# Building the constant guard rows of the attention key operands on chip instead of loading them from DRAM

A Trainium2 kernel in raw Bass, reviewed for correctness before it was run.

## The reference

~~~python
import numpy as np
import jax
import jax.numpy as jnp
def _softmax(x, axis=-1):
    return jax.nn.softmax(x, axis=axis)
def _gelu(x):
    return jax.nn.gelu(x, approximate=True)
def _silu(x):
    return jax.nn.silu(x)
def _sigmoid(x):
    return jax.nn.sigmoid(x)
def _layernorm(x, axis=-1, eps=1e-05):
    m = jnp.mean(x, axis=axis, keepdims=True)
    v = jnp.var(x, axis=axis, keepdims=True)
    return (x - m) / jnp.sqrt(v + eps)
def _scatter_add(tgt, idx, src, axis=0):
    return tgt.at[idx].add(src)
def _segment_sum(src, seg, n):
    return jax.ops.segment_sum(src, seg, n)
kernel_name = 'mk_seq_postln_d2_jaxref_r4_b70db3'
def setup_inputs(seed: int=0):
    np.random.seed(seed)
    _w = jnp.asarray
    def _L0_attn_setup():
        import jax, jax.numpy as jnp
        import numpy as np
        E = 256
        H = 16
        HD = E // H
        MAX_REL = 20
        key = jax.random.key(seed)
        ks = jax.random.split(key, 12)
        B, S = (4, 256)
        def lin_w(k):
            return jax.random.normal(k, (E, E), dtype=jnp.float32) * (1.0 / np.sqrt(E))
        return {'hidden_states': jax.random.normal(ks[0], (B, S, E), dtype=jnp.float32), 'Wq': lin_w(ks[1]), 'bq': jnp.zeros((E,), jnp.float32), 'Wk': lin_w(ks[2]), 'bk': jnp.zeros((E,), jnp.float32), 'Wv': lin_w(ks[3]), 'bv': jnp.zeros((E,), jnp.float32), 'Wo': lin_w(ks[4]), 'bo': jnp.zeros((E,), jnp.float32), 'rel_k': jax.random.uniform(ks[5], (2 * MAX_REL + 1, HD), jnp.float32, -0.24, 0.24), 'rel_v': jax.random.uniform(ks[6], (2 * MAX_REL + 1, HD), jnp.float32, -0.24, 0.24)}
    _L0_attn_in = _L0_attn_setup()
    def _L0_ffn_setup():
        import jax, jax.numpy as jnp
        import numpy as np
        B, S, H, R, F, E, K = (4, 512, 256, 64, 1024, 8, 2)
        key = jax.random.key(seed)
        k = jax.random.split(key, 7)
        s = 0.02
        return {'x': jax.random.normal(k[0], (B, S, H), dtype=jnp.float32), 'router_w': jax.random.normal(k[1], (H, E), dtype=jnp.float32) * s, 'router_b': jnp.zeros((E,), dtype=jnp.float32), 'w1': jax.random.normal(k[2], (E, H, R), dtype=jnp.float32) * s, 'w2': jax.random.normal(k[3], (E, R, F), dtype=jnp.float32) * s, 'lin2_w': jax.random.normal(k[4], (F, H), dtype=jnp.float32) * s, 'lin2_b': jnp.zeros((H,), dtype=jnp.float32)}
    _L0_ffn_in = _L0_ffn_setup()
    def _L1_attn_setup():
        import jax, jax.numpy as jnp
        import numpy as np
        DIM = 256
        HEADS = 16
        DIM_HEAD = 64
        INNER = HEADS * DIM_HEAD
        EPS = 1e-06
        def elu_feature_map(t):
            return jnp.where(t > 0, t + 1.0, jnp.exp(t))
        key = jax.random.key(seed)
        k1, k2, k3, k4 = jax.random.split(key, 4)
        B, N = (4, 2048)
        x = jax.random.normal(k1, (B, N, DIM), dtype=jnp.float32)
        s_in = 1.0 / np.sqrt(DIM)
        s_out = 1.0 / np.sqrt(INNER)
        Wqkv = jax.random.uniform(k2, (DIM, 3 * INNER), dtype=jnp.float32, minval=-s_in, maxval=s_in)
        Wout = jax.random.uniform(k3, (INNER, DIM), dtype=jnp.float32, minval=-s_out, maxval=s_out)
        bout = jax.random.uniform(k4, (DIM,), dtype=jnp.float32, minval=-s_out, maxval=s_out)
        return {'x': x, 'Wqkv': Wqkv, 'Wout': Wout, 'bout': bout}
    _L1_attn_in = _L1_attn_setup()
    def _L1_ffn_setup():
        import jax, jax.numpy as jnp
        import numpy as np
        D, H, O, E, K = (256, 512, 256, 8, 2)
        B, S = (4, 256)
        key = jax.random.key(seed)
        ks = jax.random.split(key, 8)
        scale = 0.02
        return {'hidden_states': jax.random.normal(ks[0], (B, S, D), jnp.float32), 'router_w': jax.random.normal(ks[1], (E, D), jnp.float32) * scale, 'sg': jax.random.normal(ks[2], (H, D), jnp.float32) * scale, 'su': jax.random.normal(ks[3], (H, D), jnp.float32) * scale, 'sd': jax.random.normal(ks[4], (O, H), jnp.float32) * scale, 'eg': jax.random.normal(ks[5], (E, H, D), jnp.float32) * scale, 'eu': jax.random.normal(ks[6], (E, H, D), jnp.float32) * scale, 'ed': jax.random.normal(ks[7], (E, O, H), jnp.float32) * scale}
    _L1_ffn_in = _L1_ffn_setup()
    _d = {'L0_attn_hidden_states': _L0_attn_in['hidden_states'], 'L0_attn_Wq': _L0_attn_in['Wq'], 'L0_attn_bq': _L0_attn_in['bq'], 'L0_attn_Wk': _L0_attn_in['Wk'], 'L0_attn_bk': _L0_attn_in['bk'], 'L0_attn_Wv': _L0_attn_in['Wv'], 'L0_attn_bv': _L0_attn_in['bv'], 'L0_attn_Wo': _L0_attn_in['Wo'], 'L0_attn_bo': _L0_attn_in['bo'], 'L0_attn_rel_k': _L0_attn_in['rel_k'], 'L0_attn_rel_v': _L0_attn_in['rel_v'], 'L0_ffn_router_w': _L0_ffn_in['router_w'], 'L0_ffn_router_b': _L0_ffn_in['router_b'], 'L0_ffn_w1': _L0_ffn_in['w1'], 'L0_ffn_w2': _L0_ffn_in['w2'], 'L0_ffn_lin2_w': _L0_ffn_in['lin2_w'], 'L0_ffn_lin2_b': _L0_ffn_in['lin2_b'], 'L1_attn_Wqkv': _L1_attn_in['Wqkv'], 'L1_attn_Wout': _L1_attn_in['Wout'], 'L1_attn_bout': _L1_attn_in['bout'], 'L1_ffn_router_w': _L1_ffn_in['router_w'], 'L1_ffn_sg': _L1_ffn_in['sg'], 'L1_ffn_su': _L1_ffn_in['su'], 'L1_ffn_sd': _L1_ffn_in['sd'], 'L1_ffn_eg': _L1_ffn_in['eg'], 'L1_ffn_eu': _L1_ffn_in['eu'], 'L1_ffn_ed': _L1_ffn_in['ed']}
    _x0 = _d['L0_attn_hidden_states']
    _d['L0_attn_hidden_states'] = jax.random.normal(jax.random.fold_in(jax.random.key(seed), 1), (2, 2048, 256), dtype=_x0.dtype)
    del _x0
    return _d
def reference(L0_attn_hidden_states, L0_attn_Wq, L0_attn_bq, L0_attn_Wk, L0_attn_bk, L0_attn_Wv, L0_attn_bv, L0_attn_Wo, L0_attn_bo, L0_attn_rel_k, L0_attn_rel_v, L0_ffn_router_w, L0_ffn_router_b, L0_ffn_w1, L0_ffn_w2, L0_ffn_lin2_w, L0_ffn_lin2_b, L1_attn_Wqkv, L1_attn_Wout, L1_attn_bout, L1_ffn_router_w, L1_ffn_sg, L1_ffn_su, L1_ffn_sd, L1_ffn_eg, L1_ffn_eu, L1_ffn_ed):
    def _L0_attn_ref(hidden_states, Wq, bq, Wk, bk, Wv, bv, Wo, bo, rel_k, rel_v):
        import jax, jax.numpy as jnp
        import numpy as np
        E = 256
        H = 16
        HD = E // H
        MAX_REL = 20
        B, S, _ = hidden_states.shape
        scale = jnp.sqrt(jnp.float32(HD))
        def proj(W, b):
            return (hidden_states @ W.T + b).reshape(B, S, H, HD).transpose(0, 2, 1, 3)
        q = proj(Wq, bq)
        k = proj(Wk, bk)
        v = proj(Wv, bv)
        pos = jnp.arange(S)
        idx = jnp.clip(pos[None, :] - pos[:, None], -MAX_REL, MAX_REL) + MAX_REL
        rk2 = rel_k[idx]
        rv2 = rel_v[idx]
        attn1 = jnp.einsum('bhqd,bhkd->bhqk', q, k)
        attn2 = jnp.einsum('bhqd,qkd->bhqk', q, rk2)
        attn = jax.nn.softmax((attn1 + attn2) / scale, axis=-1)
        w1 = jnp.einsum('bhqk,bhkd->bhqd', attn, v)
        w2 = jnp.einsum('bhqk,qkd->bhqd', attn, rv2)
        x = (w1 + w2).transpose(0, 2, 1, 3).reshape(B, S, E)
        out = x @ Wo.T + bo
        return out
    def _L0_ffn_ref(x, router_w, router_b, w1, w2, lin2_w, lin2_b):
        import jax, jax.numpy as jnp
        import numpy as np
        B, S, H, R, F, E, K = (4, 512, 256, 64, 1024, 8, 2)
        logits = jnp.einsum('bsh,he->bse', x, router_w) + router_b
        routing_weights = jax.nn.softmax(logits, axis=-1)
        _, topk_idx = jax.lax.top_k(routing_weights, K)
        mask = jnp.sum(jax.nn.one_hot(topk_idx, E, dtype=x.dtype), axis=-2)
        mw = routing_weights * mask
        t = jnp.einsum('bsh,ehr->bser', x, w1)
        t = t * mw[..., None]
        mixed = jnp.einsum('bser,erf->bsf', t, w2)
        h = jax.nn.gelu(mixed, approximate=False)
        out = jnp.einsum('bsf,fh->bsh', h, lin2_w) + lin2_b
        return out
    def _L1_attn_ref(x, Wqkv, Wout, bout):
        import jax, jax.numpy as jnp
        import numpy as np
        DIM = 256
        HEADS = 16
        DIM_HEAD = 64
        INNER = HEADS * DIM_HEAD
        EPS = 1e-06
        def elu_feature_map(t):
            return jnp.where(t > 0, t + 1.0, jnp.exp(t))
        B, N, D = x.shape
        qkv = x @ Wqkv
        q, k, v = jnp.split(qkv, 3, axis=-1)
        resh = lambda t: t.reshape(B, N, HEADS, DIM_HEAD).transpose(0, 2, 1, 3)
        q, k, v = (resh(q), resh(k), resh(v))
        q = elu_feature_map(q)
        k = elu_feature_map(k)
        kv = jnp.einsum('bhnd,bhnf->bhdf', k, v)
        k_sum = k.sum(axis=-2)
        qkv_out = jnp.einsum('bhnd,bhdf->bhnf', q, kv)
        q_k_sum = jnp.einsum('bhnd,bhd->bhn', q, k_sum)
        out = qkv_out / (q_k_sum[..., None] + EPS)
        out = out.transpose(0, 2, 1, 3).reshape(B, N, INNER)
        return out @ Wout + bout
    def _L1_ffn_ref(hidden_states, router_w, sg, su, sd, eg, eu, ed):
        import jax, jax.numpy as jnp
        import numpy as np
        D, H, O, E, K = (256, 512, 256, 8, 2)
        B, S = (4, 256)
        b, s, d = hidden_states.shape
        shared_out = jnp.einsum('bsh,oh->bso', jax.nn.silu(jnp.einsum('bsd,hd->bsh', hidden_states, sg)) * jnp.einsum('bsd,hd->bsh', hidden_states, su), sd)
        flat = hidden_states.reshape(-1, d)
        T = flat.shape[0]
        logits = flat @ router_w.T
        probs = jax.nn.softmax(logits.astype(jnp.float32), axis=-1)
        topk_w, topk_idx = jax.lax.top_k(probs, K)
        topk_w = topk_w / jnp.sum(topk_w, axis=-1, keepdims=True)
        topk_w = topk_w.astype(hidden_states.dtype)
        combine = jnp.zeros((T, probs.shape[-1]), hidden_states.dtype)
        combine = combine.at[jnp.arange(T)[:, None], topk_idx].add(topk_w)
        gate = jnp.einsum('td,ehd->teh', flat, eg)
        up = jnp.einsum('td,ehd->teh', flat, eu)
        eout = jnp.einsum('teh,eoh->teo', jax.nn.silu(gate) * up, ed)
        routed = jnp.einsum('teo,te->to', eout, combine)
        return shared_out + routed.reshape(b, s, -1)
    x = L0_attn_hidden_states
    x = _layernorm(x + _L0_attn_ref(x, L0_attn_Wq, L0_attn_bq, L0_attn_Wk, L0_attn_bk, L0_attn_Wv, L0_attn_bv, L0_attn_Wo, L0_attn_bo, L0_attn_rel_k, L0_attn_rel_v), axis=-1)
    x = _layernorm(x + _L0_ffn_ref(x, L0_ffn_router_w, L0_ffn_router_b, L0_ffn_w1, L0_ffn_w2, L0_ffn_lin2_w, L0_ffn_lin2_b), axis=-1)
    x = _layernorm(x + _L1_attn_ref(x, L1_attn_Wqkv, L1_attn_Wout, L1_attn_bout), axis=-1)
    x = _layernorm(x + _L1_ffn_ref(x, L1_ffn_router_w, L1_ffn_sg, L1_ffn_su, L1_ffn_sd, L1_ffn_eg, L1_ffn_eu, L1_ffn_ed), axis=-1)
    return x
_drawn_inputs = setup_inputs
def setup_inputs(seed=0):
    import zlib
    import numpy as np
    out = dict(_drawn_inputs(seed))
    spreads = {'L0_attn_bq': (0.0, 0.8),
     'L0_attn_bk': (0.0, 2.0),
     'L0_attn_bv': (0.0, 0.1),
     'L0_attn_bo': (0.0, 0.1),
     'L0_ffn_router_b': (0.0, 0.8),
     'L0_ffn_lin2_b': (0.0, 0.1)}
    factors = {'L0_attn_rel_k': 7.449,
     'L0_ffn_router_w': 8.0,
     'L0_ffn_w1': 8.0,
     'L0_ffn_w2': 8.0,
     'L0_ffn_lin2_w': 8.0,
     'L1_attn_bout': 3.344,
     'L1_ffn_router_w': 3.818,
     'L1_ffn_eg': 3.368,
     'L1_ffn_eu': 3.334,
     'L1_ffn_ed': 3.331,
     'L1_ffn_sg': 3.012,
     'L1_ffn_su': 2.938,
     'L1_ffn_sd': 2.962}
    for name, (base, spread) in spreads.items():
        noise = np.random.default_rng([zlib.crc32(name.encode()), seed]).standard_normal(out[name].shape)
        drawn = base * np.exp(spread * noise) if base else spread * noise
        out[name] = jnp.asarray(drawn.astype(out[name].dtype))
    for name, factor in factors.items():
        out[name] = (out[name] * factor).astype(out[name].dtype)
    return out
~~~

## The kernel before

This version passed the check below.

Parts that the change does not touch are left out, as marked.

~~~python
from contextlib import ExitStack
import numpy as np
import concourse.bass as bass
from concourse import mybir
F32 = mybir.dt.float32
F32R = mybir.dt.float32r
BF16 = mybir.dt.bfloat16
ALU = mybir.AluOpType
ACT = mybir.ActivationFunctionType
AX = mybir.AxisListType
RMAX = bass.bass_isa.ReduceOp.max
P = 128
B, S, E = 2, 2048, 256
T = B * S
H, HD = 16, 16
REL = 20
NREL = 2 * REL + 1
EK2 = E // P
CH = 512
NCH = T // CH
CPB = S // CH
KT = S // P
PAD = REL - 1
W = P + 2 * PAD
HALF = 1024
NH = B * H
NHP = NH + 4
VC = 50
EPS = 1e-5
def semaphores(nc, ctx, stage):
# ... lines 31 to 34 left out
    def sem(name):
        mine.append(nc.alloc_semaphore(name=f"{stage}_{name}"))
# ... lines 37 to 39 left out
def project_qkv(nc, t, scratch):
    qs, kh, kl, vs = scratch
    with ExitStack() as ctx:
        sb = lambda n, s, d: ctx.enter_context(nc.sbuf_tensor("qkv_" + n, s, d))
        ps = lambda n, s: ctx.enter_context(nc.psum_tensor("qkv_" + n, s, F32))
# ... lines 45 to 68 left out
        NU = len(units)
        NUB = NU * CPB
# ... lines 71 to 78 left out
        with nc.Block() as block:
            @block.sync
            def _(sp):
# ... lines 82 to 84 left out
                with sp.Fori(0, B) as b:
                    for c in range(CPB):
# ... lines 87 to 90 left out
                        sp.dma_start(xc[c % 2][:], t["xt"].rearrange("(k p) n -> p k n", p=P)[
                            :, :, bass.ds(b * S + c * CH, CH)]).then_inc(x_in[c % 2], 16)
                        for s, (_, _, dst, e) in enumerate(units):
                            sp.wait_ge(p3_rdy, b * NUB + c * NU + s + 1)
                            sp.dma_start(dst.rearrange("a r n -> r a n")[
# ... lines 96 to 109 left out
            def _(pe):
                pe.wait_ge(w_in, 48)
                with pe.Fori(0, B) as b:
                    for c in range(CPB):
                        x = xc[c % 2]
                        pe.wait_ge(x_in[c % 2], b * 32 + 16 * (c // 2) + 16)
                        pe.wait_ge(p1_rdy, b * NUB + c * NU)
                        for a, (w, e) in enumerate(((0, 0), (0, 1), (1, 0), (1, 1))):
                            for k in range(EK2):
                                mm = nc.tensor.matmul(acc[a][:], wts[:, w, k, e * P:(e + 1) * P], x[:, k, :],
# ... lines 120 to 128 left out
            def _(act):
                act.wait_ge(prep, 6)
                with act.Fori(0, B) as b:
                    for c in range(CPB):
                        for s, (a, key, _, _) in enumerate(units):
                            n = c * NU + s
                            act.wait_ge(qk_mm, b * 4 * CPB + 4 * c + a + 1)
# ... lines 136 to 193 left out
NPT = 6
KS = NPT * HD
Q_PARTS, K_PARTS = (0, 0, 0, 1, 1, 2), (0, 1, 2, 0, 1, 0)
TAB = P + W - 1
HEADS = 4
STEPS = 2 * KT
WI = 32
GUARD_LAG = 7
GUARD = KS
# ... lines 203 to 211 left out
BAND_ITEMS = [(w, min(w + WI, W)) for w in range(0, W, WI)]
CENTRE_ITEMS = [(w, w + WI) for w in range(PAD, PAD + P, WI)]
SIDE_ITEMS = [(0, PAD), (PAD + P, W)]
# ... lines 215 to 232 left out
def attention(nc, t, scratch, outs):
# ... lines 234 to 236 left out
    with ExitStack() as ctx:
        sb = lambda n, s, d: ctx.enter_context(nc.sbuf_tensor("att_" + n, s, d))
        sem = semaphores(nc, ctx, "att")
        ktab = [sb(f"ktab{l}", [KS, TAB], BF16) for l in range(2)]
        vtab = sb("vtab", [P, W, 3 * HD], BF16)
        with ExitStack() as tctx:
            tb = lambda n, s, d: tctx.enter_context(nc.sbuf_tensor("tab_" + n, s, d))
            tsem = semaphores(nc, tctx, "tab")
            rk, rkb, msk = tb("rk", [KS, TAB], F32), tb("rkb", [KS, 2], F32), tb("msk", [KS, 3], F32)
            kf, kr = tb("kf", [KS, TAB], F32), tb("kr", [KS, TAB], F32)
            kp = [tb(f"kp{i}", [KS, TAB], BF16) for i in range(3)]
            rv, rvb = tb("rv", [P, W, HD], F32), tb("rvb", [P, 2, HD], F32)
            vf, vr = tb("vf", [P, W, HD], F32), tb("vr", [P, W, HD], F32)
            tin, step = tsem("in"), tsem("step")
            with nc.Block() as block:
# ... lines 252 to 256 left out
                def _(dve):
                    dve.wait_ge(tin, 80)
                    n = 0
                    for l in range(2):
# ... lines 261 to 271 left out
                        nc.vector.tensor_scalar(kf[:], kp[0][:], msk[:, 0:1], None, ALU.mult).then_inc(step, 1)
                        dve.wait_ge(step, n + 6)
                        nc.vector.scalar_tensor_tensor(out=kr[:], in0=kp[1][:], scalar=msk[:, 1:2], in1=kf[:],
                                                       op0=ALU.mult, op1=ALU.add).then_inc(step, 1)
                        dve.wait_ge(step, n + 7)
                        nc.vector.scalar_tensor_tensor(out=ktab[l][:], in0=kp[2][:], scalar=msk[:, 2:3], in1=kr[:],
                                                       op0=ALU.mult, op1=ALU.add).then_inc(step, 1)
                        n += 8
                    for l, (a, b) in enumerate(((0, PAD), (PAD, W))):
                        nc.vector.tensor_tensor(vf[:, a:b, :], rv[:, a:b, :],
                                                rvb[:, l:l + 1, :].to_broadcast([P, b - a, HD]),
                                                ALU.subtract).then_inc(step, 1)
                    n += 2
                    dve.wait_ge(step, n)
                    nc.vector.tensor_copy(vtab[:, :, 0:HD], vf[:]).then_inc(step, 1)
                    dve.wait_ge(step, n + 1)
                    nc.vector.tensor_tensor(vr[:], vf[:], vtab[:, :, 0:HD], ALU.subtract).then_inc(step, 1)
                    dve.wait_ge(step, n + 2)
                    nc.vector.tensor_copy(vtab[:, :, HD:2 * HD], vr[:]).then_inc(step, 1)
                    dve.wait_ge(step, n + 3)
                    nc.vector.tensor_tensor(vtab[:, :, 2 * HD:3 * HD], vr[:], vtab[:, :, HD:2 * HD],
                                            ALU.subtract).then_inc(step, 1)
                    dve.wait_ge(step, n + 4)
        q = [sb(f"q{u}", [P, S], BF16) for u in range(HEADS)]
        k = [[sb(f"k{l}{u}", [P, S], BF16) for u in range(HEADS)] for l in range(2)]
        v = [sb(f"v{i}", [P, 2, KT * VC], BF16) for i in range(2)]
        qband = sb("qband", [KS, 2, S + 2 * PAD], BF16)
        band = [sb(f"band{i}", [P, W * 2 * KT], F32) for i in range(2)]
        pwin = [sb(f"pwin{i}", [P, 2, KT, W], BF16) for i in range(2)]
        prob = [sb(f"prob{i}", [P, HALF], F32) for i in range(4)]
        low = [sb(f"low{i}", [P, HALF], BF16) for i in range(4)]
        kmax = [sb(f"kmax{i}", [P, HALF], F32) for i in range(2)]
        allmax = sb("allmax", [P, HALF], F32)
        ghi = sb("ghi", [1, HALF], BF16)
        glo = sb("glo", [1, HALF], BF16)
        oev = [sb(f"oev{i}", [VC - 1, HALF], F32) for i in range(2)]
        rel = sb("rel", [3 * HD, 2, S], F32)
        score = [ctx.enter_context(nc.psum_tensor(f"score{i}", [P, HALF], F32)) for i in range(2)]
        shared = ctx.enter_context(nc.psum_tensor("shared", [P, HALF], F32))
        oacc = ctx.enter_context(nc.psum_tensor("oacc", [P, HALF], F32))
        zeroed = sem("zeroed")
        ones_in = sem("ones_in")
        stack_in = [sem(f"stack_in{u}") for u in range(HEADS)]
        v_in = [sem(f"v_in{i}") for i in range(2)]
        qband_in = sem("qband_in")
        score_rdy, band_added, exp_done = sem("score_rdy"), sem("band_added"), sem("exp_done")
        low_dve, low_pool, win_hi, win_lo = sem("low_dve"), sem("low_pool"), sem("win_hi"), sem("win_lo")
        pv_done, o_read = sem("pv_done"), sem("o_read")
        sh_rdy, sh_dve, sh_act = sem("sh_rdy"), sem("sh_dve"), sem("sh_act")
        add_max = sem("add_max")
        all_max, ghi_rdy, glo_rdy = sem("all_max"), sem("ghi_rdy"), sem("glo_rdy")
        guard_in = [sem(f"guard_in{i}") for i in range(2)]
        o_out = [sem(f"o_out{i}") for i in range(2)]
        rel_out = sem("rel_out")
        plan = attention_plan()
        NS = len(plan)
        NW = sum(window(s // KT, s % KT) is not None for s in range(STEPS))
        NLP = sum(s % 5 in (1, 3) for s in range(NS))
        def pool_low(s):
            return s % 5 in (1, 3)
        def uses(items):
            return np.array([len(items), sum(i[0] in ("max", "side") for i in items),
                             sum(i[0] in ("band", "centre") for i in items)])
        ahead = [("band", i) for i in range(len(BAND_ITEMS))] + [("max", s // KT, s % KT) for s in range(STEPS)]
        before = [int(x) for x in uses(ahead)]
        each = [int(x) for x in uses([i for st in plan for i in st[3] + st[5]])]
        def load_stack(sp, u, head_row):
            for stack, src, parts in ((q[u], qs, Q_PARTS), (k[0][u], kh, K_PARTS), (k[1][u], kl, K_PARTS)):
                for r, p in enumerate(parts):
                    sp.dma_start(stack[r * HD:(r + 1) * HD, :], src[p, head_row, :]).then_inc(stack_in[u], 16)
        def load_qband(sp, rows):
            for hd in range(2):
                for r, p in enumerate(Q_PARTS):
                    sp.dma_start(qband[r * HD:(r + 1) * HD, hd, PAD:PAD + S], qs[p, rows[hd], :]).then_inc(qband_in, 16)
        STACK_INC, QBAND_INC = 18 * 16, 12 * 16
        with nc.Block() as block:
            @block.sync
            def _(sp):
                for l in range(2):
                    for u in range(HEADS):
                        sp.dma_start(k[l][u][KS:P, :], t["guard_ones"]).then_inc(ones_in, 16)
                sp.wait_ge(zeroed, 2)
                load_qband(sp, [slice(0, HD), slice(HD, 2 * HD)])
                for u in range(HEADS):
                    load_stack(sp, u, slice(u * HD, (u + 1) * HD))
                    if u < 2:
                        sp.dma_start(v[u][:], vs[u].rearrange("l p c -> p l c")).then_inc(v_in[u], 16)
                def guard(half, seen, j, count):
                    sp.wait_ge(glo_rdy, seen)
                    nxt = count % HEADS
                    sp.dma_start(q[nxt][GUARD:GUARD + 1, half * HALF:(half + 1) * HALF], ghi[:]).then_inc(guard_in[half], 16)
                    sp.dma_start(q[nxt][GUARD + 1:GUARD + 2, half * HALF:(half + 1) * HALF], glo[:]).then_inc(guard_in[half], 16)
                sp.wait_ge(zeroed, HEADS + 4)
                guard(0, 1, None, 0)
                guard(1, 2, None, 0)
                sp.wait_ge(sh_rdy, len(BAND_ITEMS))
                load_qband(sp, [slice(2 * HD, 3 * HD), slice(3 * HD, 4 * HD)])
                with sp.Fori(0, NH // HEADS) as j:
                    for f, (u, half, kt, items, values, after) in enumerate(plan):
                        if kt == KT - 1:
                            guard(half, j * 2 * HEADS + 2 + 2 * u + half + 1, j, u + 1)
                        for g in values:
                            gu, ghalf, gkt = plan[g][:3]
                            if gkt == KT - 1:
                                n_half = 2 * gu + ghalf + 1
                                sp.wait_ge(o_read, j * 2 * HEADS + n_half)
                                for p in range(3):
                                    sp.dma_start(os_[p, bass.ds(j * HEADS * HD + gu * HD, HD), ghalf * HALF:(ghalf + 1) * HALF],
                                                 oev[ghalf][p * HD:(p + 1) * HD, :]).then_inc(o_out[ghalf], 16)
                                sp.dma_start(den[bass.ds(j * HEADS + gu, 1), ghalf * HALF:(ghalf + 1) * HALF],
                                             oev[ghalf][3 * HD:3 * HD + 1, :]).then_inc(o_out[ghalf], 16)
                                if ghalf == 1:
                                    sp.wait_ge(pv_done, j * NS + g + 1)
                                    load_stack(sp, gu, bass.ds(j * HEADS * HD + (gu + HEADS) * HD, HD))
                                    sp.dma_start(v[gu % 2][:], vs.rearrange("h l p c -> p h l c")[
                                        :, bass.ds(j * HEADS + gu + 2, 1)]).then_inc(v_in[gu % 2], 16)
                        if u % 2 == 0 and half == 1 and kt == KT - 1:
                            done = sum(len(st[3]) + len(st[5]) for st in plan[:f + 1])
                            sp.wait_ge(sh_rdy, j * each[0] + before[0] + done)
                            rows = j * HEADS * HD + (u + 4) * HD
                            load_qband(sp, [bass.ds(rows, HD), bass.ds(rows + HD, HD)])
                        if after:
                            done = sum(i[0] in ("max", "side") for st in plan[:f + 1] for i in st[3] + st[5])
                            sp.wait_ge(sh_dve, j * each[1] + before[1] + done)
                            for hd in range(2):
                                for p in range(3):
                                    sp.dma_start(os2[p, bass.ds(j * HEADS * HD + (u - 1 + hd) * HD, HD), :],
                                                 rel[p * HD:(p + 1) * HD, hd, :]).then_inc(rel_out, 16)
                for i in range(2):
                    sp.wait_ge(o_out[i], 64 * NH)
                    sp.wait_ge(v_in[i], 16 * (1 + NH // 2))
                    sp.wait_ge(guard_in[i], 32 * (NH + 1))
                for u in range(HEADS):
                    sp.wait_ge(stack_in[u], STACK_INC * (1 + NH // HEADS))
                sp.wait_ge(qband_in, QBAND_INC * (2 + NH // 2))
                sp.wait_ge(rel_out, 96 * NH // 2)
            def scores_of(out, u, half, kt, rows):
                for a, b, early in segments(half, kt):
                    mm = nc.tensor.matmul(out[:, a - half * HALF:b - half * HALF],
                                          k[early][u][0:rows, kt * P:(kt + 1) * P], q[u][0:rows, a:b],
                                          start=True, stop=True)
                return mm
            def band_products(item):
                w0, w1 = BAND_ITEMS[item]
                for w in range(w0, w1):
                    mm = nc.tensor.matmul(
                        shared[:, (w - w0) * 2 * KT:(w - w0 + 1) * 2 * KT].rearrange("p (h t) -> p h t", h=2),
                        ktab[0 if w < PAD else 1][:, W - 1 - w:W - 1 - w + P],
                        qband[:, :, w:w + (KT - 1) * P + 1:P], start=True, stop=True)
                return mm
            def value_band_products(w0, w1):
                for w in range(w0, w1):
                    for i in range(2):
                        mm = nc.tensor.matmul(
                            shared[0:3 * HD, (w - w0) * 2 * KT:(w - w0 + 1) * 2 * KT].rearrange("p (h t) -> p h t", h=2),
                            vtab[:, w, :], pwin[i][:, :, :, w], start=(i == 0), stop=(i == 1))
                return mm
            @block.tensor
            def _(pe):
                pe.wait_ge(zeroed, HEADS + 4)
                pe.wait_ge(ones_in, 16 * 2 * HEADS)
                pe.wait_ge(qband_in, QBAND_INC)
                n, nd, na = 0, 0, 0
                for item in ahead:
                    if item[0] == "band":
                        if n:
                            pe.wait_ge(sh_act, na)
                        band_products(item[1]).then_inc(sh_rdy, 1)
                        na += 1
                    else:
                        if nd == 0:
                            pe.wait_ge(sh_act, na)
                            pe.wait_ge(stack_in[0], STACK_INC)
                        else:
                            pe.wait_ge(sh_dve, nd)
                        scores_of(shared, 0, item[1], item[2], KS).then_inc(sh_rdy, 1)
                        nd += 1
                    n += 1
                with pe.Fori(0, NH // HEADS) as j:
                    def scores(f):
                        u, half, kt = plan[f][:3]
                        if kt == 0:
                            pe.wait_ge(guard_in[half], j * 32 * HEADS + 32 * (u + 1))
                        pe.wait_ge(exp_done, j * NS + max(f - 1, 0))
                        scores_of(score[f % 2], u, half, kt, P).then_inc(score_rdy, 1)
                    last = ("dve", 0)
                    cnt = {"dve": 0, "act": 0}
                    nw = 0
                    scores(0)
                    for f, (u, half, kt, items, values, after) in enumerate(plan):
                        if f + 1 < NS:
                            scores(f + 1)
                        nw += window(half, kt) is not None
                        def use(item):
                            nonlocal last
                            if last[0] == "dve":
                                pe.wait_ge(sh_dve, j * each[1] + before[1] + last[1])
                            else:
                                pe.wait_ge(sh_act, j * each[2] + before[2] + last[1])
                            if item[0] == "max":
                                nxt = (u + 1) % HEADS
                                if item[1:] == (0, 0):
                                    pe.wait_ge(stack_in[nxt], j * STACK_INC + (STACK_INC * 2 if nxt == 0 else STACK_INC))
                                mm = scores_of(shared, nxt, item[1], item[2], KS)
                            elif item[0] == "band":
                                if item[1] == 0:
# ... lines 478 to 490 left out
                        for g in values:
# ... lines 492 to 499 left out
                            segs = segments(ghalf, gkt)
                            for n, (a, b, early) in enumerate(segs):
                                a, b = a - ghalf * HALF, b - ghalf * HALF
                                vv = v[gu % 2][:, early, gkt * VC:gkt * VC + VC - 1]
# ... lines 504 to 512 left out
            def _(act):
# ... lines 514 to 527 left out
                with act.Fori(0, NH // HEADS) as j:
# ... lines 529 to 548 left out
                    late, guards = [], []
                    for f, (u, half, kt, items, values, after) in enumerate(plan):
                        if window(half, kt) is not None:
                            nwin += 1
# ... lines 553 to 596 left out
            def _(pool):
                nc.gpsimd.memset(qband[:, :, 0:PAD], 0.0).then_inc(zeroed, 1)
                nc.gpsimd.memset(qband[:, :, PAD + S:S + 2 * PAD], 0.0).then_inc(zeroed, 1)
                for u in range(HEADS):
                    nc.gpsimd.memset(q[u][KS:P, :], 0.0).then_inc(zeroed, 1)
                for i in range(2):
                    pool.wait_ge(zeroed, HEADS + 2 + i)
# ... lines 604 to 621 left out
                with pool.Fori(0, NH // HEADS) as j:
                    nz = 0
                    def low_part(f):
                        pool.wait_ge(all_max, j * 2 * HEADS + 2 + (f - 1) // KT if f else j * 2 * HEADS + 2)
                        pool.wait_ge(exp_done, j * NS + f + 1)
                        pool.wait_ge(pv_done, j * NS + max(f - 3, 0))
                        nc.gpsimd.tensor_tensor(low[f % 4][:], prob[f % 4][:],
                                                prob[f % 4][:].bitcast(BF16)[:, 1::2],
                                                ALU.subtract).then_inc(low_pool, 1)
                    for f, (u, half, kt, items, values, after) in enumerate(plan):
                        if pool_low(f):
                            low_part(f)
                        nz += 1
                        if kt == KT - 1:
                            all_reduce(2 + 2 * u + half, nz, j, f)
                        nz += sum(i[0] == "side" for i in after)
            @block.vector
            def _(dve):
                def band_of(pair, hd, kt, w0, w1):
                    return band[pair][:].rearrange("p (w h t) -> p w h t", h=2, t=KT)[:, w0:w1, hd, kt]
                def max_item(half, kt, pair, hd, z, m, am, j=None):
                    at = (lambda base, n: n) if j is None else (lambda base, n: j * base[0] + base[1] + n)
                    dve.wait_ge(sh_rdy, at((each[0], before[0]), z + 1))
                    win = window(half, kt)
                    if win is not None:
                        q0, q1, w0 = win
                        o = shared[:, q0 - half * HALF:q1 - half * HALF]
                        nc.vector.tensor_tensor(o, o, band_of(pair, hd, kt, w0, w0 + q1 - q0), ALU.add).then_inc(add_max, 1)
                        dve.wait_ge(add_max, at((HEADS * NW, NW), am + 1))
                    if kt == 0:
                        if j is not None:
                            dve.wait_ge(all_max, m[1])
                        nc.vector.tensor_copy(kmax[half][:], shared[:]).then_inc(sh_dve, 1)
                    else:
                        dve.wait_ge(sh_dve, at((each[1], before[1]), m[0]))
                        nc.vector.tensor_tensor(kmax[half][:], kmax[half][:], shared[:], ALU.max).then_inc(sh_dve, 1)
                def guard_low(n, j=None):
                    dve.wait_ge(ghi_rdy, n + 1 if j is None else j * 2 * HEADS + n + 1)
                    if j is not None:
                        dve.wait_ge(guard_in[(n - 1) % 2], j * 32 * HEADS + 32 * ((n - 1) // 2 + 1))
                    elif n:
                        dve.wait_ge(guard_in[0], 32)
                    nc.vector.scalar_tensor_tensor(out=glo[:], in0=allmax[0:1, :], scalar=-1.0, in1=ghi[:],
                                                   op0=ALU.mult, op1=ALU.subtract).then_inc(glo_rdy, 1)
                dve.wait_ge(sh_act, len(BAND_ITEMS))
                am = 0
                for s in range(STEPS):
                    max_item(s // KT, s % KT, 0, 0, len(BAND_ITEMS) + s, (s, 0), am)
                    am += window(s // KT, s % KT) is not None
                    if s == KT + 8:
                        guard_low(0)
                guard_low(1)
                dve.wait_ge(zeroed, HEADS + 4)
                with dve.Fori(0, NH // HEADS) as j:
                    nz, nd, na, am, ba, nlow, nwl = 0, 0, 0, 0, 0, 0, 0
                    guards = []
                    def add_band(f):
                        nonlocal ba
                        u, half, kt = plan[f][:3]
                        win = window(half, kt)
                        if win is None:
                            return
                        q0, q1, w0 = win
                        dve.wait_ge(score_rdy, j * NS + f + 1)
                        o = score[f % 2][:, q0 - half * HALF:q1 - half * HALF]
                        nc.vector.tensor_tensor(o, o, band_of(u // 2, u % 2, kt, w0, w0 + q1 - q0),
                                                ALU.add).then_inc(band_added, 1)
                    def low_part(f):
                        nonlocal nwl
                        u, half, kt = plan[f][:3]
                        dve.wait_ge(exp_done, j * NS + f + 1)
                        dve.wait_ge(pv_done, j * NS + max(f - 3, 0))
                        if not pool_low(f):
                            nc.vector.tensor_tensor(low[f % 4][:], prob[f % 4][:],
                                                    prob[f % 4][:].bitcast(BF16)[:, 1::2],
                                                    ALU.subtract).then_inc(low_dve, 1)
                        win = window(half, kt)
                        if win is not None:
                            if nwl % (2 * NW) == 0:
                                zs = sum(len(st[3]) + len(st[5]) for st in plan[:2 * STEPS * (u // 2)])
                                dve.wait_ge(sh_rdy, j * each[0] + before[0] + zs)
                            a, b, w0 = win[0] - half * HALF, win[1] - half * HALF, win[2]
                            nc.vector.tensor_tensor(pwin[1][:, u % 2, kt, w0:w0 + b - a], prob[f % 4][:, a:b],
                                                    prob[f % 4][:].bitcast(BF16)[:, 2 * a + 1:2 * b:2],
                                                    ALU.subtract).then_inc(win_lo, 1)
                            nwl += 1
                    add_band(0)
                    for f, (u, half, kt, items, values, after) in enumerate(plan):
                        if f + 1 < NS:
                            add_band(f + 1)
# ... lines 712 to 753 left out
class Names:
# ... lines 755 to 757 left out
    def sb(self, name, shape, dtype=F32):
        return self.ctx.enter_context(self.nc.sbuf_tensor(f"{self.stage}_{name}", shape, dtype))
    def ps(self, name, shape):
        return self.ctx.enter_context(self.nc.psum_tensor(f"{self.stage}_{name}", shape, F32))
def project_attention(nc, t, outs, x):
    os_, os2, den = outs
    with ExitStack() as ctx:
# ... lines 765 to 775 left out
        ND = 2 * (2 + 8) + 1
        with nc.Block() as block:
            @block.sync
            def _(sp):
                sp.dma_start(w[:], t["wo"].rearrange("(k p) n -> p k n", p=P)).then_inc(w_in, 16)
                sp.dma_start(bo[:], t["bo"]).then_inc(w_in, 16)
                with sp.Fori(0, B) as b:
                    for c in range(CPB):
# ... lines 784 to 788 left out
                        for e in range(EK2):
                            rows = bass.ds(b * E + e * P, P)
                            for i, src in enumerate((os_, os2)):
                                sp.dma_start(parts[c % 2][:, e, 3 * i:3 * i + 3, :],
                                             src.rearrange("a r n -> r a n")[rows, :, cols]).then_inc(s, 16)
# ... lines 794 to 896 left out
NEXP = 8
TILES = T // P
def route(nc, stage, t, x, weight, normalise):
    with ExitStack() as ctx:
# ... lines 901 to 913 left out
        with nc.Block() as block:
# ... lines 915 to 919 left out
            ND = 5 + 2 * 4 + 5 + (4 if normalise else 1)
# ... lines 921 to 983 left out
def load_split(nc, stage, jobs):
    with ExitStack() as ctx:
        m = Names(nc, ctx, stage)
        size = max(int(np.prod(hi.shape[1:])) for _, hi, _ in jobs)
        raw = [m.sb(f"raw{i}", [P, size]) for i in range(2)]
        ins = [m.sem(f"in{i}") for i in range(2)]
        hi_rdy, lo_rdy = m.sem("hi"), m.sem("lo")
        def view(n):
            hi = jobs[n][1]
            return raw[n % 2][:, 0:int(np.prod(hi.shape[1:]))].rearrange("p (k n) -> p k n", k=hi.shape[1])
        with nc.Block() as block:
            @block.sync
            def _(sp):
                for n, (src, _, _) in enumerate(jobs):
                    if n >= 2:
                        sp.wait_ge(lo_rdy, n - 1)
                    sp.dma_start(view(n), src).then_inc(ins[n % 2], 16)
            @block.scalar
            def _(act):
                for n, (_, hi, _) in enumerate(jobs):
                    act.wait_ge(ins[n % 2], 16 * (n // 2 + 1))
                    nc.scalar.activation(hi[:], view(n), ACT.Copy).then_inc(hi_rdy, 1)
            @block.vector
            def _(dve):
                for n, (_, hi, lo) in enumerate(jobs):
                    dve.wait_ge(hi_rdy, n + 1)
                    nc.vector.tensor_tensor(lo[:], view(n), hi[:].bitcast(F32), ALU.subtract).then_inc(lo_rdy, 1)
# ... lines 1011 to 1015 left out
RANK, FF = 64, 1024
ER = NEXP * RANK // P
FT = FF // P
# ... lines 1019 to 1131 left out
INNER, DH = 1024, 64
PAIRS = INNER // P
VA = P + 2
def linear_keys(nc, t, x, kv, ks):
    with ExitStack() as ctx:
# ... lines 1137 to 1149 left out
        NT = S // P
# ... lines 1151 to 1335 left out
HF = 512
HT = HF // P
def routed_ffn(nc, t, x, weight):
    with ExitStack() as ctx:
# ... lines 1340 to 1361 left out
        NE = NEXP + 1
# ... lines 1363 to 1480 left out
                                    [P, 4, P])).then_inc(rep_rdy, 1)
                            for h in range(HT):
                                f = c * HT + h
                                dve.wait_ge(sg_rdy, base * HT + f + 1)
                                dve.wait_ge(hw_rdy, base * HT + f)
                                nc.vector.tensor_tensor(su[:], sg[h % 2][:], up[h % 2][:], ALU.mult).then_inc(su_rdy, 1)
                                dve.wait_ge(su_rdy, base * HT + f + 1)
                                dve.wait_ge(wb_rdy, base + c + 1)
                                dve.wait_ge(hl_rdy, base * HT + max(f - 1, 0))
                                nc.vector.tensor_tensor(hw[h % 2][:], su[:], wb[c][:], ALU.mult).then_inc(hw_rdy, 1)
                                if f:
                                    low(base, f - 1)
                        low(base, 2 * HT - 1)
                        for c in range(2):
                            dve.wait_ge(out_mm, base + c + 1)
                            here = x[:, :, bass.ds(mm_ * 2 * CH + c * CH, CH)]
                            dve.wait_ge(x_rdy, base + c)
                            nc.vector.tensor_tensor(here, here, out[:], ALU.add).then_inc(x_rdy, 1)
                next_high(dve, expert, split_low)
def transformer(nc, t, out):
    dram = lambda n, s, d: nc.dram_tensor(n, s, d, kind="Internal").ap()
    scratch = (dram("q_parts", [3, NHP * HD, S], BF16), dram("k_late", [3, NHP * HD, S], BF16),
               dram("k_early", [3, NHP * HD, S], BF16), dram("v_parts", [NHP, 2, P, KT * VC], BF16))
    sums = (dram("value_sums", [3, NH * HD, S], F32), dram("band_sums", [3, NH * HD, S], F32),
            dram("denominators", [NH, S], F32))
    project_qkv(nc, t, scratch)
    attention(nc, t, scratch, sums)
    with nc.sbuf_tensor("x", [P, EK2, T], F32) as x, nc.sbuf_tensor("weight", [P, TILES, NEXP + 1], F32) as weight:
        project_attention(nc, t, sums, x)
        layer_norm(nc, "ln0", x)
        route(nc, "route0", t, x, weight[:, :, 1:NEXP + 1], False)
        low_rank_ffn(nc, t, x, weight[:, :, 1:NEXP + 1])
        layer_norm(nc, "ln1", x)
        with nc.sbuf_tensor("kv", [P, B * PAIRS, P], F32) as kv, nc.sbuf_tensor("ks", [P, B * PAIRS, P], F32) as ks:
            linear_keys(nc, t, x, kv, ks)
            linear_attention(nc, t, x, kv, ks)
        layer_norm(nc, "ln2", x)
        route(nc, "route1", t, x, weight[:, :, 1:NEXP + 1], True)
        routed_ffn(nc, t, x, weight)
        layer_norm(nc, "ln3", x, out)
def layouts(i):
    import ml_dtypes
    c = np.ascontiguousarray
    heads = lambda v: np.tile(v, H)
    halves = lambda v: c(v.reshape(EK2, P).T)
    rk, rv = i["L0_attn_rel_k"], i["L0_attn_rel_v"]
    far = 2 * REL
    place = lambda d: np.clip(d, -REL, REL) + REL
    masks = np.zeros((KS, 3), np.float32)
    for r, p in enumerate(K_PARTS):
        masks[r * HD:(r + 1) * HD, p] = 1
    ones = np.zeros((P - KS, S), ml_dtypes.bfloat16)
    ones[:2] = 1
    m, w = np.meshgrid(np.arange(P), np.arange(W), indexing="ij")
    def expert(g, u, d):
        rows = lambda a: a.reshape(-1, P, a.shape[1]).transpose(1, 0, 2).reshape(P, -1)
        return np.concatenate([rows(c(g.T)), rows(c(u.T)), rows(c(d.T))], 1)
    experts = [expert(i["L1_ffn_sg"], i["L1_ffn_su"], i["L1_ffn_sd"])] + [
        expert(i["L1_ffn_eg"][e], i["L1_ffn_eu"][e], i["L1_ffn_ed"][e]) for e in range(NEXP)]
    wqkv = i["L1_attn_Wqkv"]
    return {
        "xt": c(i["L0_attn_hidden_states"].reshape(T, E).T),
        "wqkv": c(np.stack([i[f"L0_attn_W{n}"].T for n in "qkv"])),
        "cols": c(np.stack([i["L0_attn_bq"], i["L0_attn_bk"], heads(rk[far]), heads(rk[0])], 1)),
        "rows": c(np.broadcast_to(np.stack([i["L0_attn_bv"], heads(rv[far]), heads(rv[0])]), (P, 3, E))),
        "rk": c(np.tile(rk[place(np.arange(TAB) - (W - 1 - PAD))].T, (NPT, 1))),
        "rkb": c(np.tile(np.stack([rk[far], rk[0]], 1), (NPT, 1))),
        "msk": masks,
        "rv": c(rv[place(m - w + PAD)]),
        "rvb": c(np.broadcast_to(np.stack([rv[far], rv[0]]), (P, 2, HD))),
        "guard_ones": ones,
        "wo": c(i["L0_attn_Wo"].T), "bo": halves(i["L0_attn_bo"]),
        "route0_w": c(i["L0_ffn_router_w"]), "route0_b": c(np.broadcast_to(i["L0_ffn_router_b"], (P, NEXP))),
        "route1_w": c(i["L1_ffn_router_w"].T), "route1_b": np.zeros((P, NEXP), np.float32),
        "iota": c(np.broadcast_to(np.arange(NEXP, dtype=np.float32), (P, NEXP))),
        "ident": np.eye(P, dtype=np.float32),
        "w1": c(i["L0_ffn_w1"].transpose(1, 0, 2).reshape(E, NEXP * RANK)),
        "w2": c(i["L0_ffn_w2"].reshape(NEXP * RANK, FF)),
        "w3": c(i["L0_ffn_lin2_w"]), "b3": halves(i["L0_ffn_lin2_b"]),
        "wkv": c(wqkv[:, INNER:]), "wq1": c(wqkv[:, :INNER]),
        "wout": c(i["L1_attn_Wout"]), "bout": halves(i["L1_attn_bout"]),
        "experts": c(np.stack(experts)),
    }
def kernel(**inputs):
    import concourse.bacc as bacc
    from concourse.bass_utils import run_bass_kernel_spmd
    nc = bacc.Bacc("TRN2", target_bir_lowering=False, num_devices=1)
    arrays = {f"in_{n}": a for n, a in layouts({n: np.asarray(a) for n, a in inputs.items()}).items()}
    t = {n[3:]: nc.dram_tensor(n, a.shape, mybir.dt.from_np(a.dtype), kind="ExternalInput").ap()
         for n, a in arrays.items()}
    out = nc.dram_tensor("out_t", [E, T], F32, kind="ExternalOutput").ap()
    transformer(nc, t, out)
    got = run_bass_kernel_spmd(nc, [arrays], core_ids=[0])
    return np.ascontiguousarray(got.results[0]["out_t"].T).reshape(B, S, E)
~~~

## The change

The eight key operands `k[l][u]` carry 32 rows beyond the 96 data rows: two rows of ones, which multiply the guard rows of `q`, and thirty rows of zeros. The change stops shipping these rows as the input `guard_ones` and stops the eight DMAs that loaded it. The vector engine now clears rows `KS:P` of each operand and then sets the two guard rows to 1.0. The tensor engine waits on a new semaphore, `ones_set`, before its first product.

~~~diff
--- before.py
+++ after.py
@@ -309,9 +309,9 @@
         score = [ctx.enter_context(nc.psum_tensor(f"score{i}", [P, HALF], F32)) for i in range(2)]
         shared = ctx.enter_context(nc.psum_tensor("shared", [P, HALF], F32))
         oacc = ctx.enter_context(nc.psum_tensor("oacc", [P, HALF], F32))
         zeroed = sem("zeroed")
-        ones_in = sem("ones_in")
+        ones_set = sem("ones_set")
         stack_in = [sem(f"stack_in{u}") for u in range(HEADS)]
         v_in = [sem(f"v_in{i}") for i in range(2)]
         qband_in = sem("qband_in")
         score_rdy, band_added, exp_done = sem("score_rdy"), sem("band_added"), sem("exp_done")
@@ -346,11 +346,8 @@
         STACK_INC, QBAND_INC = 18 * 16, 12 * 16
         with nc.Block() as block:
             @block.sync
             def _(sp):
-                for l in range(2):
-                    for u in range(HEADS):
-                        sp.dma_start(k[l][u][KS:P, :], t["guard_ones"]).then_inc(ones_in, 16)
                 sp.wait_ge(zeroed, 2)
                 load_qband(sp, [slice(0, HD), slice(HD, 2 * HD)])
                 for u in range(HEADS):
                     load_stack(sp, u, slice(u * HD, (u + 1) * HD))
@@ -428,9 +425,9 @@
                 return mm
             @block.tensor
             def _(pe):
                 pe.wait_ge(zeroed, HEADS + 4)
-                pe.wait_ge(ones_in, 16 * 2 * HEADS)
+                pe.wait_ge(ones_set, 4 * HEADS)
                 pe.wait_ge(qband_in, QBAND_INC)
                 n, nd, na = 0, 0, 0
                 for item in ahead:
                     if item[0] == "band":
@@ -662,8 +659,14 @@
                     elif n:
                         dve.wait_ge(guard_in[0], 32)
                     nc.vector.scalar_tensor_tensor(out=glo[:], in0=allmax[0:1, :], scalar=-1.0, in1=ghi[:],
                                                    op0=ALU.mult, op1=ALU.subtract).then_inc(glo_rdy, 1)
+                operands = [k[l][u] for l in range(2) for u in range(HEADS)]
+                for o in operands:
+                    nc.vector.memset(o[KS:P, :], 0.0).then_inc(ones_set, 1)
+                for n, o in enumerate(operands):
+                    dve.wait_ge(ones_set, n + 1)
+                    nc.vector.memset(o[GUARD:GUARD + 2, :], 1.0).then_inc(ones_set, 1)
                 dve.wait_ge(sh_act, len(BAND_ITEMS))
                 am = 0
                 for s in range(STEPS):
                     max_item(s // KT, s % KT, 0, 0, len(BAND_ITEMS) + s, (s, 0), am)
@@ -1518,9 +1521,8 @@
         route(nc, "route1", t, x, weight[:, :, 1:NEXP + 1], True)
         routed_ffn(nc, t, x, weight)
         layer_norm(nc, "ln3", x, out)
 def layouts(i):
-    import ml_dtypes
     c = np.ascontiguousarray
     heads = lambda v: np.tile(v, H)
     halves = lambda v: c(v.reshape(EK2, P).T)
     rk, rv = i["L0_attn_rel_k"], i["L0_attn_rel_v"]
@@ -1528,10 +1530,8 @@
     place = lambda d: np.clip(d, -REL, REL) + REL
     masks = np.zeros((KS, 3), np.float32)
     for r, p in enumerate(K_PARTS):
         masks[r * HD:(r + 1) * HD, p] = 1
-    ones = np.zeros((P - KS, S), ml_dtypes.bfloat16)
-    ones[:2] = 1
     m, w = np.meshgrid(np.arange(P), np.arange(W), indexing="ij")
     def expert(g, u, d):
         rows = lambda a: a.reshape(-1, P, a.shape[1]).transpose(1, 0, 2).reshape(P, -1)
         return np.concatenate([rows(c(g.T)), rows(c(u.T)), rows(c(d.T))], 1)
@@ -1547,9 +1547,8 @@
         "rkb": c(np.tile(np.stack([rk[far], rk[0]], 1), (NPT, 1))),
         "msk": masks,
         "rv": c(rv[place(m - w + PAD)]),
         "rvb": c(np.broadcast_to(np.stack([rv[far], rv[0]]), (P, 2, HD))),
-        "guard_ones": ones,
         "wo": c(i["L0_attn_Wo"].T), "bo": halves(i["L0_attn_bo"]),
         "route0_w": c(i["L0_ffn_router_w"]), "route0_b": c(np.broadcast_to(i["L0_ffn_router_b"], (P, NEXP))),
         "route1_w": c(i["L1_ffn_router_w"].T), "route1_b": np.zeros((P, NEXP), np.float32),
         "iota": c(np.broadcast_to(np.arange(NEXP, dtype=np.float32), (P, NEXP))),
~~~

## The check

The check is the build for the chip, then a run in the instruction-level simulator with its race detector on. The run must end, and the outputs must be finite and agree with the reference within bounds. The ways it can end:

A. it passes
B. a data race: two accesses to the same memory (SBUF, PSUM or DRAM) that nothing orders, a PSUM bank conflict among them
C. a semaphore race: a wait that different increments can meet, or an increment or clear that is not ordered with a wait and can change what the wait sees
D. deadlock or hang: instructions wait on each other for ever, whether the build finds the cycle, the simulator stops, or the run times out
E. NaN or inf turns up in an output or on the way
F. wrong values: finite, but they differ from the reference by more than the check allows
G. a read of memory that was never written or still holds another tile's data, or an access out of bounds
H. the build refuses the kernel: no space, an operand or instruction that the hardware rules do not allow, or a check of the builder such as low-precision accumulation
I. the chip stops the program with an error

## The review, before the run

**Values and shapes.** `KS = NPT * HD = 96` and `GUARD = KS`. The old array was `np.zeros((P - KS, S))` with `ones[:2] = 1`, so partitions 96 and 97 held ones and 98 to 127 held zeros. The new code writes zeros to `o[KS:P, :]` and ones to `o[GUARD:GUARD + 2, :]`, over all S columns, for the same eight tensors. Both 1.0 and 0.0 are exact in bf16. Both writes start at partition 96, a quadrant boundary, and span 32 and 2 partitions. Clearing all 32 rows first avoids a write that starts at partition 98.

**Zero memset against ones memset.** Rows 96 and 97 are written twice by the same engine. The Trainium skill's page "VectorE: DVE Perf Modes" warns that the pipeline drain does not replace a semaphore between dependent instructions. The code has one: `dve.wait_ge(ones_set, n + 1)`. Zero memset n supplies increment n + 1. All eight zero memsets precede the first ones memset in one in-order queue, so value n + 1 implies that operand n has been cleared.

**Counts.** There are 8 + 8 = 16 increments, all from the vector engine and all outside the `Fori`. The tensor engine waits for `4 * HEADS = 16`, the final value, so no partial set of increments can satisfy it. Nothing shown clears or increments the semaphore inside the stage.

**Memset against the tensor engine's reads.** `pe.wait_ge(ones_set, 4 * HEADS)` stands before the `ahead` items and the loop. The 96-row reads and the later `P`-row reads therefore follow every memset. The guard rows of `k` are never rewritten, because `load_stack` touches only rows `r * HD:(r + 1) * HD` with r below 6, that is rows 0 to 95.

**Memset against `load_stack` DMAs.** Nothing orders these on the same tensor, but the partitions are disjoint: 96 to 127 against 0 to 95. The passing version already has this form on `q`. Pool's memset of `q[u][KS:P, :]` is unordered with the `q` loads that SP issues after `sp.wait_ge(zeroed, 2)`.

**Reused SBUF.** The `k` tensors are allocated after `tctx` closes, so they may lie over the table scratch or over buffers of `project_qkv`. The table work ends with `dve.wait_ge(step, n + 4)` on the same engine, and the table block then closes. Pool memsets of `q` and `qband` in the passing version rely on that same block boundary. Moving the first writer of `k` from an SP DMA to the vector engine needs no new edge.

**Deadlock.** The sixteen memsets come before `dve.wait_ge(sh_act, len(BAND_ITEMS))` and wait only on the vector engine itself. The tensor engine's new wait is always met. SP loses eight DMAs and none of its waits. The old `ones_in` wait ordered the tensor engine only after those DMAs and SP's entry to the block.

**Build and names.** `ones_in`, `t["guard_ones"]` and `ml_dtypes` are removed together with every visible use. `t` is built from the dictionary returned by `layouts`, so the dropped key leaves no undeclared input. The new locals `o` and `n` do not disturb the helpers: `max_item` and `add_band` bind their own `o`, and `guard_low` takes `n` as a parameter. The semaphore count is unchanged.

**Uninitialised reads.** Every row of `k` that `scores_of(..., P)` reads is either loaded or memset. `q` rows 98 to 127 are still cleared by Pool, and rows 96 and 97 come from `guard`.

**Numerics.** The products see identical operands, so the result should not move.

**Least trusted place.** The double write of rows 96 and 97 deserves the least trust, and the per-operand wait closes it. What remains is a hidden use of a removed name, or of `k` as a local, in the omitted vector-engine lines.

Chances: A 94%, B 2%, C 1%, D 0.5%, E 0.5%, F 0.5%, G 0.5%, H 1%, I 0%.

Forecast: A

## The result

The version passed the check.

## Which parts matter

Each of these was run through the same check:

- the change without its part at lines 666 to 666 (from `dve.wait_ge(sh_act, len(BAND_ITEMS))`) of the kernel before: deadlocked ("DeadlockException: Deadlock detected! / simulate(): machine quiescent with 13 timeline(s) still parked — deadlock: /   core 0 I-1223: parked on SemWait { wait: SyncWait { sync_type: semaphore, id: 124, ant_name: Some("att_glo_rdy"), wait_mode: sem_ge_imm, wait_value: Some(1), wait_reg: None }, receive_overhead_ns: 0 }")

## Why

The version passed, so the replacement of eight DMAs by sixteen memsets kept both the values and the order. Four places carry the risk.

**Who supplies `ones_set`.** The tensor engine stops at `pe.wait_ge(ones_set, 4 * HEADS)` before its first product. With `HEADS = 4` it needs 16. The vector engine gives 8 increments from the loop over `o[KS:P, :]` and 8 from the loop over `o[GUARD:GUARD + 2, :]`. All 16 come from one in-order queue and none lies inside the `Fori`, so the total is reached only when every memset has finished.

The run without the inserted vector-engine lines shows that the wait depends on them: it deadlocked, and the printed wait is `att_glo_rdy` at 1. In the visible code that fits `guard(0, 1, None, 0)` on the sync engine, which comes after its loads and `sp.wait_ge(zeroed, HEADS + 4)`. The holder is `guard_low(0)` on the vector engine. It stands after `dve.wait_ge(sh_act, len(BAND_ITEMS))` and after the steps that consume products through `sh_rdy`. The products stand after `pe.wait_ge(ones_set, 4 * HEADS)`. With no memset, the tensor engine never passes that line, no product appears, the vector engine cannot reach `guard_low(0)`, and the sync engine waits for ever. The message names no engine, and the scalar engine's step between `sh_rdy` and `sh_act` is in lines left out, so that link is inferred.

The same chain shows why the position matters. The memsets stand before `dve.wait_ge(sh_act, len(BAND_ITEMS))` and wait on nothing but themselves. Placed after that line, the vector engine would wait for band products while the tensor engine waited for the memsets. That is a cycle by reading; it was not run.

**The double write of rows 96 and 97.** The first memset clears rows 96 to 127 and the second puts ones in two of them. `dve.wait_ge(ones_set, n + 1)` orders the pair. Zero memset number n, counted from 0, brings the semaphore to n + 1, and no ones memset is issued before all eight zero memsets. Without the wait, two overlapping writes on one engine would have only queue order between them. With the loops swapped and that wait left out, the zeros would erase the ones, and the guard term would drop out of the scores. Neither was run.

**The values and the other rows.** The removed array had ones in its first two rows of 32 and zeros in the rest. The new code makes the same bytes, because `GUARD = KS = 96` and both constants are exact in bf16. `load_stack` fills rows `r * HD` to `(r + 1) * HD` for six parts, so rows 0 to 95, and never touches the memset rows. The loads and the memsets therefore need no order between them. Inside the loop the score products read `k[early][u][0:rows, ...]` with `rows = P`. Rows 96 to 127 have their writers ahead of the `ones_set` wait, and rows 0 to 95 come from `load_stack`, for which the tensor engine waits through `stack_in`.

**Memory used before.** The `k` tensors are allocated after `tctx` closes and may share addresses with the table scratch. In the passing run the race detector found no unordered access between the memsets and any earlier user of those addresses; whether they do share addresses is not shown.

**Not settled.** The run with the part left out shows that the increments the memsets carry are needed for progress. It does not show that the inner `ones_set` wait is needed, nor that the tensor engine's wait is the only thing ordering its reads.

## On a chip

A simulator pass does not tell whether sixteen memsets on the vector engine are faster or slower than the eight DMAs they replace; nothing shown measures it. For the double write, the Trainium skill's page "VectorE: DVE Perf Modes" reports stale reads on trn2 between dependent vector instructions without a semaphore; it measures a read after a write, not two overlapping writes, and the code has the semaphore in any case.

## The review in hindsight

The forecast was right. The step that decided it was counting "8 + 8 = 16 increments" against `4 * HEADS = 16`, together with the observation that the memsets "come before `dve.wait_ge(sh_act, len(BAND_ITEMS))` and wait only on the vector engine itself". The run without the memsets bears out the dependence: with the increments gone, the program stops.

Giving the double write its own check was also sound, and `dve.wait_ge(ones_set, n + 1)` answers it. That answer rests on reading the code, since no run left the wait out. The remaining doubt, a hidden use of a removed name in omitted lines, was settled by the pass.

## What to carry to other kernels

When a constant moves from a DMA load to an on-chip write, recount the new increments against the wait that replaces the old one. Then check that the writer issues them before any wait that depends, through other engines, on the reader. Here the reader stood still without those increments, and the deadlock was reported at a semaphore several steps away, so trace a parked wait back to the first missing increment. Where the vector engine writes overlapping rows twice, look for a wait or an explicit drain between the two writes.
